# A change to a kernel

A Trainium2 kernel in raw Bass. Each change is traced through the code before it is run; then its result is given, and at the end why.

## The inputs

The reference program's inputs, by name, type and shape:

~~~text
x: float32 [3125, 256]
src: int32 [53125]
dst: int32 [53125]
edge_type_4: int32 [53125]
L0_gnn_W: float32 [256, 256]
L0_gnn_a_l: float32 [1, 4, 64]
L0_gnn_a_r: float32 [1, 4, 64]
L0_ffn_attention_mask: float32 [8, 1, 1, 256]
L0_ffn_wr: float32 [256, 1]
L0_ffn_br: float32 [1]
L0_ffn_w1: float32 [256, 1024]
L0_ffn_b1: float32 [1024]
L0_ffn_w2: float32 [1024, 256]
L0_ffn_b2: float32 [256]
L1_gnn_self_W: float32 [256, 256]
L1_gnn_self_b: float32 [256]
L1_gnn_rel_W: float32 [4, 256, 256]
L1_ffn_router_w: float32 [8, 256]
L1_ffn_w1: float32 [8, 256, 256]
L1_ffn_b1: float32 [8, 256]
L1_ffn_w2: float32 [8, 256, 256]
L1_ffn_b2: float32 [8, 256]
~~~

## The kernel

This version passes the check below. Parts that the changes do not touch are left out, as marked.

~~~python
from contextlib import ExitStack
import concourse.bass as bass
from concourse import mybir
ALU = mybir.AluOpType
ACT = mybir.ActivationFunctionType
AX = mybir.AxisListType.X
F32 = mybir.dt.float32
F16 = mybir.dt.float16
BF16 = mybir.dt.bfloat16
I32 = mybir.dt.int32
U16 = mybir.dt.uint16
ENG = mybir.EngineType
RMAX = bass.bass_isa.ReduceOp.max
N = 3125
E = 53125
D = 256
NP = 125
NT = N // NP
EC = E // NP
HEADS = 4
# ... lines 21 to 29 left out
PAIRS = (E + NT * (PAIR - 1)) // PAIR
COLS = 2 * PAIRS
GRP = 8
GROUPS = COLS // GRP
TILES_B = (E + NT * 127) // 128
GROUPS_B = (TILES_B + GRP - 1) // GRP
COLS_B = GROUPS_B * GRP
QUADS = GRP // 2
DEEP = 3
# ... lines 39 to 44 stand in the diff
U5 = 5
SPANS = ((0, 112), (112, NP))
STORE = 16 * len(SPANS)
SETS = NT // U5
SPLIT = ((0, 375), (375, 250))
BIG = 12582912.0
LOW = 2048
CHAINS = 25
PSTEPS = EC // CHAINS
# ... lines 54 to 56 left out
MOE_TILES = (2 * N + EXP * 127) // 128
MOE_BODY = 14
MOE_HALF = MOE_BODY // 2
MOE_TURNS = MOE_TILES // MOE_BODY
W1B = 2 * D + D + 2
KTH = 32
assert GROUPS * GRP == COLS and COLS_B <= COLS and SORT_STEPS * SORT_N == EC and PSTEPS * CHAINS == EC
assert MOE_TURNS * MOE_BODY == MOE_TILES and 2 * SORT_STEPS < GROUPS
# ... lines 65 to 67 left out
    def up(self):
        self.n += 1
        return 1
class Floor:
    def __init__(self, nc, at):
        self.nc, self.at = nc, at
    def tile(self, name, shape, dt=F32):
        size = 2 if dt in (F16, BF16, U16) else 4
        for n in shape[1:]:
            size *= n
        t = self.nc.alloc_sbuf_tensor_at(name, list(shape), dt, offset=self.at)
        self.at += (size + 31) // 32 * 32
        assert self.at <= 229344, (name, self.at)
        return t
def build(nc, x, src, dst, etype, W, a_l, a_r, wr, br, w1, b1, w2, b2,
          self_W, self_b, rel_W, router, mw1, mb1, mw2, mb2, out):
    ctx = ExitStack()
    sem = lambda name: ctx.enter_context(nc.semaphore(name))
    sems = lambda name, n: [sem(f"{name}_{k}") for k in range(n)]
    ps = ctx.enter_context(nc.psum_tensor("ps", [128, 8, 512], F32))
# ... lines 88 to 99 stand in the diff
    gath = base.tile("gath", [128, RING, AW])
    hot_at = base.at
    hot = base.tile("hot", [128, RING, NP])
    stats = base.tile("stats", [NP, NT, 6])
    first_root = base.tile("first_root", [1, 1])
    mean, var, tmp25, rstd, nmr = (base.tile(n, [NP, NT]) for n in ("mean", "var", "tmp25", "rstd", "nmr"))
    xs = base.tile("xs", [NP, U5, D])
    xt = base.tile("xt", [128, U5, 2, NP])
    words = {"a": 1, "b": 2}
    unit, units, cols = {"a": PAIR, "b": 128}, {"a": PAIRS, "b": COLS_B}, {"a": COLS, "b": COLS_B}
    local = {g: base.tile(f"local_{g}", [128, cols[g]]) for g in "ab"}
    index = {g: base.tile(f"index_{g}", [128, cols[g]], I32) for g in "ab"}
    acc_at = {g: base.tile(f"acc_at_{g}", [1, units[g]], I32) for g in "ab"}
    hl_at = base.tile("hl_at", [1, PAIRS], I32)
    hl_parts = base.tile("hl_parts", [NP, NT * 3 * HEADS], BF16)
    gmax = base.tile("gmax", [128, HEADS])
    low = Floor(nc, base.at)
    keys = {g: low.tile(f"key_{g}", [NP, EC], I32) for g in "ab"}
    type_i = low.tile("type_i", [NP, EC], I32)
    w_cat = low.tile("w_cat", [128, 2, 264])
    w_t = low.tile("w_t", [128, 2, D])
    a_bd = low.tile("a_bd", [128, 2, 8])
    hbuf = low.tile("hbuf", [NP, U5, AW])
    hrl = low.tile("hrl", [128, NT, 2 * HEADS])
    hl_r = low.tile("hl_r", [NP, NT, HEADS])
    gm = low.tile("gm", [128, HEADS])
    plan = {g: low.tile(f"plan_{g}", [NP, 4, EC]) for g in "ab"}
    src_f, dst_f, typed_f, tmp_e = (low.tile(n, [NP, EC]) for n in ("src_f", "dst_f", "typed_f", "tmp_e"))
    tile_f, pos = ({g: low.tile(f"{n}_{g}", [NP, EC]) for g in "ab"} for n in ("tile_f", "pos"))
    local_f = low.tile("local_f", [NP, EC])
    key_f, oth_f = {"a": src_f, "b": dst_f}, {"a": dst_f, "b": typed_f}
    above_b, mark_b, unmark_b, ones_b = (low.tile(n, [128, 128], BF16) for n in ("above_b", "mark_b", "unmark_b", "ones_b"))
    early = Floor(nc, hot_at)
    totals = early.tile("totals", [1, NT, CHAINS])
    prefix = early.tile("prefix", [1, NT * CHAINS + 1])
    bases = early.tile("bases", [1, NT, CHAINS])
    cnt, whole, shift = (low.tile(n, [1, NT]) for n in ("cnt", "whole", "shift"))
    ends = low.tile("ends", [1, 2, NT])
    end_col = low.tile("end_col", [NT, 2])
    reach = {g: early.tile(f"reach_{g}", [NT, units[g]]) for g in "ab"}
    unit_tile = low.tile("unit_tile", [1, COLS_B])
    assert early.at <= hot_at + 4 * RING * NP
    in_tile = {g: m.bitcast(BF16)[:, 0:NT * EC].rearrange("p (q e) -> p q e", e=EC) for g, m in (
        ("a", acc[:, :]), ("b", gath[0:NP, :, :].rearrange("p s c -> p (s c)")))}
# ... lines 144 to 149 stand in the diff
    hot_t = low.tile("hot_t", [NP, 2, GRP, 128], BF16)
    hle = low.tile("hle", [128, 2, GRP * HEADS])
    score = low.tile("score", [128, 2, 2, GRP * HEADS])
    expo = low.tile("expo", [128, 2, GRP * HEADS])
    mid = Floor(nc, base.at)
    wide = mid.tile("wide", [128, NT * D])
    self_s = mid.tile("self_s", [128, 2, D])
    sb_s = mid.tile("sb_s", [NP, D])
    moe_at = mid.at
# ... lines 159 to 170 left out
    assert b1_s_at >= low.at
# ... lines 172 to 189 left out
    dest_i, node_i = (end.tile(n, [128, MOE_TILES], I32) for n in ("dest_i", "node_i"))
# ... lines 191 to 195 left out
    at_w1, at_w2 = (end.tile(n, [1, MOE_TILES], I32) for n in ("at_w1", "at_w2"))
    slot, slot_row, slot_col, coef = (end.tile(n, [NP, 2, NT]) for n in ("slot", "slot_row", "slot_col", "coef"))
    y_buf = end.tile("y_buf", [128, MOE_BODY, D])
# ... lines 199 to 201 left out
    hot_er = acc[:, 0:NT * 128].bitcast(F16).rearrange("p (j r) -> p j r", r=128)
    hot_ec = wide[0:NP, 0:2 * NT * MOE_TILES].bitcast(F16).rearrange("p (k t v c) -> p k t v c", k=2, v=2, c=MOE_TILES)
    w1_flat = w1b[:, :, :].rearrange("p e n -> p (e n)")
    vector_step, scalar_step, pool_step = sem("vector_step"), sem("scalar_step"), sem("pool_step")
    vn, an, pn = Steps(), Steps(), Steps()
    pool_ready = sem("pool_ready")
    CONSTS, ABD, HRL, ACC0, GMAX, ACC1, ONES1, IOTAS = range(1, 9)
    src_in, dst_in, typ_in, w_in, a_in, x_in = (sem(n) for n in ("src_in", "dst_in", "typ_in", "w_in", "a_in", "x_in"))
    ffn_in, rel_in, moe_in = sem("ffn_in"), sem("rel_in"), sem("moe_in")
    tiles_marked, totals_made, bases_ready = sem("tiles_marked"), sem("totals_made"), sem("bases_ready")
    rank_made, rank_read = sem("rank_made"), sem("rank_read")
    ends_turned, reach_ready, reach_summed = sem("ends_turned"), sem("reach_ready"), sem("reach_summed")
    planned, slots_ready = sem("sorts_planned"), sem("slots_ready")
    var_ready, root_done, norm_ready = sem("var_ready"), sem("root_done"), sem("norm_ready")
    w_turned_p, w_turned_a, wa_made, wa_copied = (sem(n) for n in ("w_turned_p", "w_turned_a", "wa_made", "wa_copied"))
    x_normed, x_turned, xt_copied = sem("x_normed"), sem("x_turned"), sem("xt_copied")
    h_made, h_copied, rows_stored = sem("h_made"), sem("h_copied"), sems("rows_stored", U5)
    rows_hot = {g: sem(f"rows_hot_{g}") for g in "ab"}
    cols_hot = {g: sem(f"cols_hot_{g}") for g in "ab"}
# ... lines 221 to 226 stand in the diff
    picked, pick_summed, scored, exp_done = sem("picked"), sem("pick_summed"), sem("scored"), sem("exp_done")
    rows_weighed = sem("rows_weighed")
    summed = {g: sem(f"pairs_summed_{g}") for g in "ab"}
    added = {g: sem(f"pairs_added_{g}") for g in "ab"}
    acc_normed, x1_made, x_added, dotted = sem("acc_normed"), sem("x1_made"), sem("x_added"), sem("dotted")
    wcol_ready, wcol_turned, wrow_ready, w_stored, wall_in = (
        sem(n) for n in ("wcol_ready", "wcol_turned", "wrow_ready", "w_stored", "wall_in"))
    up_made, gelu_done, down_made, ffn_copied, b2_added, x2_made = (
        sem(n) for n in ("up_made", "gelu_done", "down_made", "ffn_copied", "b2_added", "x2_made"))
    y_made, y_copied = sem("y_made"), sem("y_copied")
    rel_hot, self_made, self_added = sem("rel_hot"), sem("self_made"), sem("self_added")
    rs_turned, rt_copied = sem("rs_turned"), sem("rt_copied")
    third_summed, third_relu, x3_made = sem("third_summed"), sem("third_relu"), sem("x3_made")
    logit_made, logit_copied, logit_ready, prob_exp = (sem(n) for n in ("logit_made", "logit_copied", "logit_ready", "prob_exp"))
    routed, route_made = sem("routed"), sem("route_made")
    er_col, er_tile, er_row, er_hot, nodes_made = (sem(n) for n in ("er_col", "er_tile", "er_row", "er_hot", "nodes_made"))
    moe_ready = sem("moe_ready")
    turned, first_done, second_done, gelu_e, rows_in, staged, y_done = (
        sem(n) for n in ("turned", "first_done", "second_done", "gelu_e", "rows_in", "staged", "y_done"))
    y_put = sems("y_put", MOE_BODY)
    y_in, combined, out_stored = sems("y_in", SETS), sem("combined"), sem("out_stored")
# ... lines 248 to 253 stand in the diff
    acc_cols = lambda t, n: acc[:, t * AW:t * AW + n]
    rows3 = lambda tile: tile.rearrange("p (s h) -> p s h", h=HEADS)
    b8 = lambda tile: tile[:, :].unsqueeze(2).to_broadcast([NP, NT, EXP])
    spread = lambda v, n: v.unsqueeze(len(v.shape)).to_broadcast([*v.shape, n])
    ALL = slice(0, NT)
    set_of = lambda i, n=1: slice(i * U5, (i + n) * U5)
    TURN = {"h": 0, "ffn": NT, "rel": 2 * NT, "self": 3 * NT, "moe": 4 * NT}
    def offsets(engine, table, at, n, top_value):
# ... lines 262 to 264 left out
    def setup_pool(p):
        p.memset(ones[:, :], 1.0).then_inc(pool_step, pn.up())
        p.wait_ge(pool_step, pn.n)
        for tile, op, cm in ((ident, ALU.is_equal, -1), (before, ALU.is_gt, -1), (upto, ALU.is_ge, -1), (lower, ALU.is_gt, 1)):
            p.affine_select(tile[:, :], ones[:, :], pattern=[[-cm, 128]], compare_op=op, fill=0.0, base=0, channel_multiplier=cm)
        for tile, n in ((iota_c, COLS), (iota_r, 128), (iota_n, 128)):
            p.iota(tile[:, :], [[1, n]], base=0, channel_multiplier=0, allow_small_or_imprecise_dtypes=True)
        p.memset(ones_b[:, :], 1.0)
        p.memset(prefix[:, 0:1], 0.0)
        p.memset(zeros_e[:, :], 0.0).then_inc(pool_ready, 1)
        p.memset(a_bd[:, :, :], 0.0).then_inc(pool_ready, 1)
        p.memset(hrl[:, :, :], -3.0e38).then_inc(pool_ready, 1)
    def setup_sync(s):
        ev = lambda v: v.rearrange("(p c) -> p c", c=EC)
        s.dma_start(keys["a"][:, :], ev(src)).then_inc(src_in, 16)
        s.dma_start(keys["b"][:, :], ev(dst)).then_inc(dst_in, 16)
        x_rows = x.rearrange("(t p) d -> p t d", p=NP)
        for lo, hi in SPANS:
            s.dma_start(xa[lo:hi, :, :], x_rows[lo:hi, :, :]).then_inc(x_in, 16)
# ... lines 284 to 289 stand in the diff
                            a[0, h, :].rearrange("(d o) -> d o", o=1)).then_inc(a_in, 16)
    def marks_vector(v):
        v.wait_ge(pool_ready, CONSTS)
        v.tensor_copy(above_b[:, :], before[:, :])
        v.tensor_scalar(mark_b[:, :], ident[:, :], MARK, None, ALU.mult).then_inc(vector_step, vn.up())
        v.wait_ge(vector_step, vn.n)
        v.tensor_tensor(mark_b[:, :], mark_b[:, :], above_b[:, :], ALU.add).then_inc(vector_step, vn.up())
        v.wait_ge(vector_step, vn.n)
        v.tensor_scalar(unmark_b[:, :], mark_b[:, :], -1.0, None, ALU.mult).then_inc(tiles_marked, 1)
# ... lines 299 to 302 left out
        v.wait_ge(vector_step, vn.n)
    def mark_tiles(v, g, lo, hi):
        for q in range(lo, hi):
            ins = v.tensor_scalar(in_tile[g][:, q, :], tile_f[g][:, :], float(q), None, ALU.is_equal)
        if hi == NT and lo < hi:
            ins.then_inc(tiles_marked, 1)
    def chain_bases(v, g, n):
        v.wait_ge(totals_made, n + 1)
        for h, (lo, m) in enumerate(CHAIN_HALVES):
# ... lines 312 to 318 stand in the diff
        last = prefix[:, 1:].rearrange("p (t j) -> p t j", j=CHAINS)
        v.tensor_tensor(cnt[:, :], last[:, :, CHAINS - 1], first[:, :, 0], ALU.subtract).then_inc(vector_step, vn.up())
        v.wait_ge(vector_step, vn.n)
        v.tensor_scalar(whole[:, :], cnt[:, :], 1.0 / unit[g], (unit[g] - 1) / 2 / unit[g], ALU.mult, ALU.add).then_inc(vector_step, vn.up())
        v.wait_ge(vector_step, vn.n)
        v.tensor_scalar(whole[:, :], whole[:, :], BIG, BIG, ALU.add, ALU.subtract).then_inc(vector_step, vn.up())
        v.wait_ge(vector_step, vn.n)
        v.tensor_tensor_scan(ends[:, n, :], whole[:, :], zeros_e[0:1, 0:NT], -MARK / unit[g], ALU.add, ALU.add).then_inc(vector_step, vn.up())
        v.wait_ge(vector_step, vn.n)
        v.tensor_tensor(shift[:, :], ends[:, n, :], whole[:, :], ALU.subtract).then_inc(vector_step, vn.up())
        v.wait_ge(vector_step, vn.n)
        v.scalar_tensor_tensor(shift[:, :], shift[:, :], float(unit[g]), first[:, :, 0], ALU.mult, ALU.subtract).then_inc(vector_step, vn.up())
        v.wait_ge(vector_step, vn.n)
        v.tensor_tensor(bases[:, :, :], first, shift[:, :].unsqueeze(2).to_broadcast([1, NT, CHAINS]), ALU.add).then_inc(bases_ready, 1)
    def chain_totals(t, g, n):
# ... lines 334 to 336 left out
        for h, (lo, m) in enumerate(CHAIN_HALVES):
            for i in range(PSTEPS):
                ins = t.matmul(ps[0:1, 4 + h, 0:NT * m], ones_b[0:NP, 0:1], in_tile[g][:, :, i * CHAINS + lo:i * CHAINS + lo + m],
                               start=(i == 0), stop=(i == PSTEPS - 1))
        ins.then_inc(totals_made, 1)
    def rank_edges(t, g, n):
# ... lines 343 to 345 left out
        for i in range(PSTEPS):
            for h, (lo, m) in enumerate(CHAIN_HALVES):
                at = lambda k: in_tile[g][:, :, k * CHAINS + lo:k * CHAINS + lo + m]
# ... lines 349 to 354 left out
    def read_rank(v, g, n, i):
        for h, (lo, m) in enumerate(CHAIN_HALVES):
            v.wait_ge(rank_made, 2 * (PSTEPS * n + i) + h + 1)
            v.tensor_reduce(pos[g][:, i * CHAINS + lo:i * CHAINS + lo + m],
                            ps[0:NP, 4 + h, 0:NT * m].rearrange("p (t j) -> p j t", j=m), AX, ALU.max).then_inc(rank_read, 1)
    def finish_places(v, g, n):
        v.wait_ge(rank_read, 2 * PSTEPS * (n + 1))
        row, column = plan[g][:, 0, :], plan[g][:, 1, :]
        v.tensor_scalar(column, pos[g][:, :], 1.0 / 128, -63.5 / 128, ALU.mult, ALU.add)
        v.scalar_tensor_tensor(local_f[:, :], tile_f[g][:, :], -float(NP), key_f[g][:, :], ALU.mult, ALU.add).then_inc(vector_step, vn.up())
        v.wait_ge(vector_step, vn.n)
        v.tensor_scalar(column, column, BIG, BIG, ALU.add, ALU.subtract).then_inc(vector_step, vn.up())
        v.wait_ge(vector_step, vn.n)
        v.scalar_tensor_tensor(row, column, -128.0, pos[g][:, :], ALU.mult, ALU.add).then_inc(vector_step, vn.up())
    def finish_words(v):
        low_bits, high_bits = plan["a"][:, 2, :], plan["a"][:, 3, :]
        v.tensor_scalar(high_bits.bitcast(I32), local_f[:, :], 2.0 * 2 ** 23, 4.0 * 2 ** 23, ALU.mult, ALU.add)
        v.tensor_scalar(tmp_e[:, :], oth_f["a"][:, :], float(LOW), 15.0 * LOW, ALU.is_ge, ALU.mult).then_inc(vector_step, vn.up())
        v.wait_ge(vector_step, vn.n)
# ... lines 374 to 379 stand in the diff
        v.wait_ge(vector_step, vn.n)
        v.tensor_scalar(tmp_e[:, :], tmp_e[:, :], BIG, BIG, ALU.add, ALU.subtract).then_inc(vector_step, vn.up())
        v.wait_ge(vector_step, vn.n)
        v.scalar_tensor_tensor(pay2, tmp_e[:, :], -float(LOW), oth_f["b"][:, :], ALU.mult, ALU.add)
        v.scalar_tensor_tensor(pay1, tmp_e[:, :], 128.0, local_f[:, :], ALU.mult, ALU.add).then_inc(vector_step, vn.up())
        v.wait_ge(vector_step, vn.n)
        v.tensor_scalar(pay1, pay1, 1.0, None, ALU.add).then_inc(planned, 1)
    def unit_tiles_tensor(t):
        t.wait_ge(rank_read, 4 * PSTEPS)
# ... lines 389 to 400 left out
    def unit_tiles_vector(v):
        for n, g in enumerate("ab"):
            v.wait_ge(reach_summed, n + 1)
            tiles = unit_tile[:, 0:units[g]]
            v.tensor_scalar(tiles, ps[0:1, 4 + n, 0:units[g]], float(NT - 1), None, ALU.min).then_inc(vector_step, vn.up())
            v.wait_ge(vector_step, vn.n)
            if g == "a":
                v.tensor_scalar(hl_at[:, :], tiles, float(3 * HEADS), None, ALU.mult)
            v.tensor_scalar(acc_at[g][:, :], tiles, float(AW), None, ALU.mult).then_inc(vector_step, vn.up())
# ... lines 410 to 435 left out
    def h_steps_scalar(a):
        a.wait_ge(norm_ready, 1)
        for step in range(NT + 2):
# ... lines 439 to 450 left out
            if t >= 0:
# ... lines 452 to 455 left out
                if t == 0:
                    a.wait_ge(pool_ready, HRL)
                a.copy(hrl[0:NP, t, :], ps[0:NP, 2 + t % 2, D:264]).then_inc(h_copied, 1)
            yield
    def h_weights_tensor(t_eng):
        t_eng.wait_ge(pool_ready, CONSTS)
# ... lines 462 to 497 left out
    def rows_hot_step(v, g, i, c):
# ... lines 499 to 502 left out
        at = i * SORT_N + lo
        numbers = iota_r[0:NP, :] if g == "a" else iota_p[0:NP, :]
        v.tensor_tensor(hot_r[:, lo:hi, :], numbers.unsqueeze(1).to_broadcast([NP, n, 128]),
                        plan[g][:, 0, at:at + n].unsqueeze(2).to_broadcast([NP, n, 128]), ALU.is_equal).then_inc(rows_hot[g], 1)
    def col_hot_step(v, g, i, c, j):
# ... lines 508 to 510 left out
        at = i * SORT_N + j
        if g == "a":
            ins = v.tensor_scalar(hot_of[g][:, j, 0:cols[g]], iota_c[0:NP, 0:cols[g]], plan[g][:, 1, at:at + 1], plan[g][:, 3, at:at + 1],
                                  ALU.is_equal, ALU.mult)
        else:
            ins = v.tensor_scalar(hot_of[g][:, j, 0:cols[g]], iota_c[0:NP, 0:cols[g]], plan[g][:, 1, at:at + 1], None, ALU.is_equal)
# ... lines 517 to 524 left out
    def weigh_step(a, g, i, c):
# ... lines 526 to 528 left out
        for j in range(*CHUNKS[c]):
            at = i * SORT_N + j
            for k in range(words[g]):
                ins = a.mul(pay[:, k, j, :], hot_r[:, j, :], plan[g][:, 2 + k, at:at + 1])
# ... lines 533 to 538 left out
                ins = t.matmul(ps[:, 6 + k, 0:cols[g]], pay[:, k, j, :], hot_of[g][:, j, 0:cols[g]], start=False, stop=False, skip_group_check=True)
        ins.then_inc(moved[g], 1)
    def open_sort(t, g):
        for k in range(words[g]):
            t.matmul(ps[:, 6 + k, 0:COLS], zeros_e[0:NP, 0:128], iota_c[0:NP, :], start=True, stop=False, skip_group_check=True)
    def close_sort(t, g):
        for k in range(words[g]):
            ins = t.matmul(ps[:, 6 + k, 0:COLS], zeros_e[0:NP, 0:128], iota_c[0:NP, :], start=False, stop=True, skip_group_check=True)
        ins.then_inc(sort_closed, 1)
# ... lines 548 to 554 stand in the diff
        v.tensor_scalar(local["a"][:, :], local_i, -2.0, None, ALU.add).then_inc(vector_step, vn.up())
        v.wait_ge(vector_step, vn.n)
        v.tensor_scalar(index["a"][:, :], word.bitcast(I32), 20, LOW, ALU.logical_shift_right, ALU.bitwise_and)
        v.tensor_scalar(word.bitcast(I32), word.bitcast(I32), 13, LOW - 1, ALU.logical_shift_right, ALU.bitwise_and).then_inc(vector_step, vn.up())
        v.wait_ge(vector_step, vn.n)
        v.tensor_tensor(index["a"][:, :], index["a"][:, :], word.bitcast(I32), ALU.bitwise_or).then_inc(slots_ready, 1)
    def unpack_pays(v):
        high, low_s, high_s = hi_s[:, 0:COLS_B], ps[:, 7, 0:COLS_B], ps[:, 6, 0:COLS_B]
        v.wait_ge(sort_closed, 2)
        v.tensor_scalar(high, high_s, 1.0 / 128, -(NP / 2) / 128, ALU.mult, ALU.add).then_inc(vector_step, vn.up())
        v.wait_ge(vector_step, vn.n)
        v.tensor_scalar(high, high, BIG, BIG, ALU.add, ALU.subtract).then_inc(vector_step, vn.up())
        v.wait_ge(vector_step, vn.n)
        v.scalar_tensor_tensor(index["b"][:, :], high, float(LOW), low_s, ALU.mult, ALU.add)
        v.scalar_tensor_tensor(local["b"][:, :], high, -128.0, high_s, ALU.mult, ALU.add).then_inc(vector_step, vn.up())
# ... lines 570 to 577 stand in the diff
        v.tensor_copy(dst_f[:, :], keys["b"][:, :])
        v.wait_ge(src_in, 16)
        v.tensor_copy(src_f[:, :], keys["a"][:, :]).then_inc(vector_step, vn.up())
        v.wait_ge(vector_step, vn.n)
        tile_numbers(v, "a")
        mark_tiles(v, "a", 0, NT)
        v.wait_ge(typ_in, 16)
        v.tensor_copy(tmp_e[:, :], type_i[:, :]).then_inc(vector_step, vn.up())
        v.wait_ge(vector_step, vn.n)
        v.scalar_tensor_tensor(typed_f[:, :], tmp_e[:, :], float(N), src_f[:, :], ALU.mult, ALU.add)
# ... lines 588 to 595 left out
        norm_scale(v, 1, ALL)
        for i in range(PSTEPS):
            mark_tiles(v, "b", NT * i // PSTEPS, NT * (i + 1) // PSTEPS)
            read_rank(v, "a", 0, i)
        finish_places(v, "a", 0)
        finish_words(v)
        chain_bases(v, "b", 1)
        for i in range(PSTEPS):
            read_rank(v, "b", 1, i)
# ... lines 605 to 611 stand in the diff
            if i == 0:
                reach_vector(v)
            if i == 1:
                unit_tiles_vector(v)
        unpack_words(v)
        parts = hl_parts[:, :].rearrange("p (t h c) -> p t h c", t=NT, h=HEADS)
        hl = hrl[0:NP, :, HEADS:]
        v.wait_ge(h_copied, NT)
        v.tensor_copy(parts[:, :, :, 0], hl).then_inc(vector_step, vn.up())
# ... lines 621 to 625 left out
        v.tensor_tensor(hl_r[:, :, :], hl_r[:, :, :], parts[:, :, :, 1], ALU.subtract).then_inc(vector_step, vn.up())
        v.wait_ge(vector_step, vn.n)
        v.tensor_copy(parts[:, :, :, 2], hl_r[:, :, :]).then_inc(parts_ready, 1)
        v.tensor_reduce(gm[:, :], hrl[:, :, 0:HEADS].rearrange("p t h -> p h t"), AX, ALU.max).then_inc(gm_ready, 1)
    def front_scalar(a):
        a.wait_ge(pool_ready, CONSTS)
        norm_root(a, 1, ALL)
        h_weights_scalar(a)
        steps = h_steps_scalar(a)
# ... lines 635 to 641 stand in the diff
    def front_tensor(t):
        t.wait_ge(pool_ready, CONSTS)
        chain_totals(t, "a", 0)
        h_weights_tensor(t)
        rank_edges(t, "a", 0)
        chain_totals(t, "b", 1)
        steps = h_steps_tensor(t)
        for _ in range(H_FIRST):
            next(steps)
# ... lines 651 to 657 stand in the diff
            if i == 0:
                unit_tiles_tensor(t)
        close_sort(t, "a")
    def gather_group(p, k, table, width, g):
        per = GRP * 128 // unit[g]
        for half in range(2):
            if k >= DEEP:
                p.wait_ge(summed[g], per * (k - DEEP) + per // 2 * (half + 1))
            for s in range(half * 4, half * 4 + 4):
                col = k * GRP + s
                p.indirect_dma_start(gath[:, ring(k) + s, 0:width], None, table,
                                     bass.IndirectOffsetOnAxis(ap=index[g][:, col:col + 1], axis=0)
                                     ).then_inc(s_gath[ring(k) + s], 16)
    def attention_pool(p):
        p.wait_ge(gm_ready, 1)
        p.partition_all_reduce(gmax[:, :], gm[:, :], 128, RMAX).then_inc(pool_ready, 1)
# ... lines 674 to 676 left out
        for k in range(GROUPS):
            gather_group(p, k, h_tab, AW, "a")
    def one_hots(v, k, g, ready):
        if k >= DEEP:
            v.wait_ge(summed[g], GRP * 128 // unit[g] * (k - DEEP + 1))
        at = local[g][:, k * GRP:(k + 1) * GRP]
        v.tensor_tensor(hot[:, ring(k):ring(k) + GRP, :], iota_p[:, 0:NP].unsqueeze(1).to_broadcast([128, GRP, NP]),
                        at.unsqueeze(2).to_broadcast([128, GRP, NP]), ALU.is_equal).then_inc(ready, 1)
    def add_unit(v, g, q, offset, width):
# ... lines 686 to 688 left out
        at = acc[:, bass.ds(offset, width)]
        v.tensor_tensor(at, at, ps[0:NP, 4 + q % 2, 0:width], ALU.add).then_inc(added[g], 1)
    def sum_unit(t, g, k, j, width):
# ... lines 692 to 695 left out
        for e in range(n):
            s = ring(k) + n * j + e
            ins = t.matmul(ps[0:NP, 4 + q % 2, 0:width], hot[:, s, :], gath[:, s, 0:width], start=(e == 0), stop=(e == n - 1))
        ins.then_inc(summed[g], 1)
    def attention_vector(v):
        hr_max = gmax[:, :].unsqueeze(1).to_broadcast([128, GRP, HEADS])
        v.wait_ge(slots_ready, 1)
        v.wait_ge(pool_ready, GMAX)
        v.tensor_copy(iota_p, iota_n[:, :]).then_inc(vector_step, vn.up())
        v.wait_ge(vector_step, vn.n)
        for k in range(2):
            one_hots(v, k, "a", hot_ready)
        for k in range(GROUPS):
            g, lo = k % 2, ring(k)
            steps = hot_steps(v, "b", k // 2, k % 2) if k < 2 * SORT_STEPS else iter(())
            v.wait_ge(picked, k + 1)
            v.tensor_reduce(hle[:, g, :], ps[:, 2, 0:GRP * 12].rearrange("p (s c) -> p s c", c=3), AX, ALU.add).then_inc(pick_summed, 1)
            next(steps, None)
# ... lines 714 to 720 stand in the diff
            v.scalar_tensor_tensor(score[:, g, :, :], score[:, g, :, :], SLOPE, score[:, g, :, :], ALU.mult, ALU.max).then_inc(vector_step, vn.up())
            next(steps, None)
            v.wait_ge(vector_step, vn.n)
            v.tensor_tensor(expo[:, g, :], score[:, g, 0, :], score[:, g, 1, :], ALU.subtract).then_inc(scored, 1)
            for _ in range(3):
                next(steps, None)
            v.wait_ge(exp_done, k + 1)
            for half in range(2):
                rows = gath[:, lo + 4 * half:lo + 4 * half + 4, 0:D].rearrange("p s (h d) -> p s h d", h=HEADS)
                by = weight_p(g)[:, 4 * half:4 * half + 4, :]
                v.tensor_tensor(rows, rows, by.unsqueeze(3).to_broadcast([128, 4, HEADS, HD]), ALU.mult).then_inc(rows_weighed, 1)
            if k + 2 < GROUPS:
# ... lines 733 to 735 left out
            if k % LOAD == 0:
                acc_off = offsets(ENG.DVE, acc_at["a"], QUADS * k, QUADS * min(LOAD, GROUPS - k), (NT - 1) * AW)
            for j in range(QUADS):
                add_unit(v, "a", QUADS * k + j, acc_off[QUADS * (k % LOAD) + j], AW)
            if k == 2 * SORT_STEPS - 1:
                unpack_pays(v)
    def copy_hots(a, k):
        for half in range(2):
            a.wait_ge(hot_turned, 2 * k + half + 1)
            a.copy(hot_t[:, k % 2, half * 4:half * 4 + 4, :], ps[0:NP, half, :].rearrange("p (s e) -> p s e", s=4)).then_inc(hot_copied, 1)
    def attention_scalar(a):
        for k in range(2):
            copy_hots(a, k)
        for k in range(GROUPS):
            lo = ring(k)
# ... lines 751 to 753 left out
            if k < 2 * SORT_STEPS:
                weigh_step(a, "b", k // 2, k % 2)
            if k + 2 < GROUPS:
                a.wait_ge(picked, k + 1)
                copy_hots(a, k + 2)
    def turn_hots(t, k):
        t.wait_ge(hot_ready, k + 1)
        for half in range(2):
            if k:
                t.wait_ge(hot_copied, 2 * (k - 1) + half + 1)
            for s in range(4):
                ins = t.transpose(ps[0:NP, half, s * 128:(s + 1) * 128], hot[:, ring(k) + half * 4 + s, :], ident[:, :])
            ins.then_inc(hot_turned, 1)
    def attention_tensor(t):
# ... lines 768 to 772 left out
        for k in range(-1, GROUPS):
            n = k + 1
            if n < GROUPS:
                if n % LOAD == 0:
                    hl_off = offsets(ENG.PE, hl_at, QUADS * n, QUADS * min(LOAD, GROUPS - n), (NT - 1) * 3 * HEADS)
# ... lines 778 to 780 left out
                for s in range(GRP):
                    ins = t.matmul(ps[:, 2, s * 12:s * 12 + 12], hot_t[:, n % 2, s, :],
                                   hl_parts[:, bass.ds(hl_off[QUADS * (n % LOAD) + s // 2], 12)], start=True, stop=True)
# ... lines 784 to 786 left out
            for half in range(2):
                t.wait_ge(rows_weighed, 2 * k + half + 1)
                for j in range(2 * half, 2 * half + 2):
                    sum_unit(t, "a", k, j, AW)
            if k + 2 < GROUPS:
                turn_hots(t, k + 2)
            if k < 2 * SORT_STEPS:
                move_step(t, "b", k // 2, k % 2)
            if k == 2 * SORT_STEPS - 1:
# ... lines 796 to 824 left out
    def ffn_vector(v):
# ... lines 826 to 831 left out
        def divide(i):
            rows = acc3[:, set_of(i), 0:D].rearrange("p t (h d) -> p t h d", h=HEADS)
            v.tensor_tensor(rows, rows, dinv[:, set_of(i), :].unsqueeze(3).to_broadcast([NP, U5, HEADS, HD]), ALU.mult).then_inc(acc_normed, 1)
# ... lines 835 to 919 left out
    def ffn_scalar(a):
# ... lines 921 to 932 left out
        for i in range(SETS):
            for c in range(HC):
                for half, (lo, n) in enumerate(SPLIT):
                    m = 16 * i + 2 * c + half
# ... lines 937 to 956 left out
    def ffn_tensor(t_eng):
        def turn(t):
# ... lines 959 to 963 left out
            for k in range(2):
                ins = t_eng.transpose(ffn_turn(t)[:, k * NP:(k + 1) * NP], acc[:, t * AW + k * 128:t * AW + (k + 1) * 128], ident[0:NP, 0:NP])
# ... lines 966 to 969 left out
        for i in range(SETS):
            for c in range(HC):
                for half, (lo, n) in enumerate(SPLIT):
                    m = 16 * i + 2 * c + half
# ... lines 974 to 1005 left out
    def table_pool(p):
        p.wait_ge(norm_ready, 5)
        p.memset(acc[:, :], 0.0).then_inc(pool_ready, 1)
        p.memset(gath[:, :, D:AW], 1.0).then_inc(pool_ready, 1)
    def table_tensor(t_eng):
        t_eng.wait_ge(rel_in, 16 * 6)
        for step in range(NT + 1):
# ... lines 1013 to 1016 left out
            if t >= 0:
# ... lines 1018 to 1021 left out
                for half in range(2):
                    for k in range(2):
                        ins = t_eng.matmul(ps[0:NP, b + half, :], xt[:, t % U5, k, :],
                                           rel_s[:, k, 2 * half:2 * half + 2, :].rearrange("p r d -> p (r d)"), start=(k == 0), stop=(k == 1))
# ... lines 1026 to 1062 left out
    def relation_pool(p):
# ... lines 1064 to 1066 left out
        for k in range(GROUPS_B):
            gather_group(p, k, y_tab, D, "b")
    def relation_vector(v):
        v.wait_ge(slots_ready, 2)
        v.wait_ge(pool_ready, ONES1)
# ... lines 1072 to 1075 left out
        for k in range(GROUPS_B):
# ... lines 1077 to 1092 left out
    def relation_tensor(t):
        t.wait_ge(pool_ready, ONES1)
        for k in range(GROUPS_B):
            if k < NT:
                t.wait_ge(x_normed, TURN["self"] + k + 1)
                if k:
                    t.wait_ge(xt_copied, TURN["self"] + k)
                for c in range(2):
                    ins = t.transpose(ps[:, 0, c * NP:(c + 1) * NP], xs[:, 0, c * 128:(c + 1) * 128], ident[0:NP, 0:NP])
# ... lines 1102 to 1108 stand in the diff
                if k:
                    t.wait_ge(self_added, k)
                for c in range(2):
                    ins = t.matmul(ps[0:NP, 1, 0:D], xt[:, 0, c, :], self_s[:, c, :], start=(c == 0), stop=(c == 1))
                ins.then_inc(self_made, 1)
    def route_pool(p):
        p.iota(order[:, :, :], [[0, NT], [-1, EXP]], base=EXP, channel_multiplier=0, allow_small_or_imprecise_dtypes=True)
        p.iota(tile_id[:, :, :], [[KTH, 2], [1, NT]], base=0, channel_multiplier=0, allow_small_or_imprecise_dtypes=True)
        p.iota(dump[:, :], [[128, MOE_TILES]], base=2 * N + 2, channel_multiplier=1, allow_small_or_imprecise_dtypes=True)
        p.iota(row_id[:, :], [[1, 1]], base=1, channel_multiplier=1, allow_small_or_imprecise_dtypes=True).then_inc(pool_ready, 1)
# ... lines 1119 to 1191 left out
    def route_vector(v):
# ... lines 1193 to 1227 left out
        v.wait_ge(pool_ready, IOTAS)
# ... lines 1229 to 1268 left out
        for e in range(EXP):
            ins = v.tensor_tensor_scan(place[:, :, e], sel[:, :, e], zeros_e[0:NP, 0:NT], offs_e[:, e:e + 1], ALU.add, ALU.add)
        ins.then_inc(vector_step, vn.up())
        v.wait_ge(route_made, 4)
        v.tensor_scalar(tile_e[:, :], ps[0:1, 4, 0:MOE_TILES], float(EXP - 1), None, ALU.min).then_inc(vector_step, vn.up())
        v.wait_ge(vector_step, vn.n)
        v.tensor_scalar(at_w1[:, :], tile_e[:, :], float(W1B), None, ALU.mult)
# ... lines 1276 to 1278 left out
        v.tensor_reduce(slot[:, 1, :], place[:, :, :], AX, ALU.max)
        v.tensor_reduce(s1[:, :], place[:, :, :], AX, ALU.add).then_inc(vector_step, vn.up())
        v.wait_ge(vector_step, vn.n)
        v.tensor_tensor(slot[:, 0, :], s1[:, :], slot[:, 1, :], ALU.subtract).then_inc(vector_step, vn.up())
        v.wait_ge(vector_step, vn.n)
        v.tensor_scalar(slot_row[:, :, :], slot[:, :, :], 1.0 / 128, -63.5 / 128, ALU.mult, ALU.add).then_inc(vector_step, vn.up())
# ... lines 1285 to 1287 left out
        v.scalar_tensor_tensor(slot_row[:, :, :], slot_col[:, :, :], -128.0, slot[:, :, :], ALU.mult, ALU.add).then_inc(vector_step, vn.up())
# ... lines 1289 to 1295 left out
        v.tensor_tensor(sel[:, :, :], place[:, :, :], b8(slot[:, 1, :]), ALU.is_equal).then_inc(vector_step, vn.up())
# ... lines 1297 to 1304 left out
        tiles, rows = ps[:, 6, MOE_TILES:2 * MOE_TILES], ps[:, 6, 0:MOE_TILES]
        v.tensor_scalar(kth[:, :], tiles, float(KTH), None, ALU.is_ge).then_inc(vector_step, vn.up())
        v.wait_ge(vector_step, vn.n)
        v.scalar_tensor_tensor(node_f[:, :], kth[:, :], -float(KTH), tiles, ALU.mult, ALU.add).then_inc(vector_step, vn.up())
        v.wait_ge(vector_step, vn.n)
        v.scalar_tensor_tensor(node_f[:, :], node_f[:, :], float(NP), rows, ALU.mult, ALU.add).then_inc(vector_step, vn.up())
# ... lines 1311 to 1319 left out
    def moe_pool(p):
# ... lines 1321 to 1323 left out
        def gather_x(u):
            if u >= MOE_BODY:
                p.wait_ge(turned, u - MOE_BODY + 1)
            p.indirect_dma_start(gath[:, u % MOE_BODY, 0:D], None, xn_tab,
                                 bass.IndirectOffsetOnAxis(ap=node_i[:, u:u + 1], axis=0)).then_inc(s_gath[u % MOE_BODY], 16)
        for u in range(MOE_BODY):
            gather_x(u)
        for u in range(MOE_TILES):
            p.wait_ge(y_done, u + 1)
            p.indirect_dma_start(y_nodes, bass.IndirectOffsetOnAxis(ap=dest_i[:, u:u + 1], axis=0),
                                 y_buf[:, u % MOE_BODY, :], None).then_inc(y_put[u % MOE_BODY], 16)
            if u + MOE_BODY < MOE_TILES:
# ... lines 1336 to 1342 stand in the diff
            u = step
            if u < MOE_TILES:
                t.wait_ge(s_gath[u % MOE_BODY], moe_gathered(u))
                if u >= 2:
                    t.wait_ge(rows_in, u - 1)
                for k in range(2):
                    ins = t.transpose(ps[:, u % 2, k * 128:(k + 1) * 128], gath[:, u % MOE_BODY, k * 128:(k + 1) * 128], ident[:, :])
                ins.then_inc(turned, 1)
# ... lines 1351 to 1362 left out
            if u >= 0:
                if u % MOE_BODY == 0:
                    w2_at = offsets(ENG.PE, at_w2, u, MOE_BODY, (EXP - 1) * 2 * D)
# ... lines 1366 to 1368 left out
                for c in range(2):
                    ins = t.matmul(ps[:, 4 + u % 2, 0:D], hid_e[:, u % 2, c, :], mw2_s[:, bass.ds(w2_at[u % MOE_BODY] + c * D, D)],
                                   start=(c == 0), stop=(c == 1))
                ins.then_inc(second_done, 1)
    def moe_vector(v):
        v.wait_ge(moe_in, MOE_IN)
        at = {}
        for step in range(MOE_TILES + 2):
            u = step
            if u < MOE_TILES:
                if u % MOE_BODY == 0:
                    at[u // MOE_BODY] = offsets(ENG.DVE, at_w1, u, MOE_BODY, (EXP - 1) * W1B)
                if u >= 2:
                    v.wait_ge(first_done, u - 1)
                w1_at = at[u // MOE_BODY][u % MOE_BODY]
                v.tensor_copy(w1_now[:, u % 2, :, :].rearrange("p k n -> p (k n)"), w1_flat[:, bass.ds(w1_at, 2 * D)]).then_inc(staged, 1)
# ... lines 1385 to 1387 left out
            if u >= 0:
                v.wait_ge(second_done, u + 1)
                if u >= MOE_BODY:
                    v.wait_ge(y_put[u % MOE_BODY], 16 * (u // MOE_BODY))
                w1_at = at[u // MOE_BODY][u % MOE_BODY]
                v.tensor_tensor(y_buf[:, u % MOE_BODY, :], ps[:, 4 + u % 2, 0:D], w1_flat[:, bass.ds(w1_at + 2 * D, D)], ALU.add).then_inc(y_done, 1)
    def moe_scalar(a):
        a.wait_ge(moe_ready, 1)
        a.wait_ge(moe_in, MOE_IN)
        for u in range(MOE_TILES):
            if u % MOE_BODY == 0:
                b_at = offsets(ENG.Activation, at_w1, u, MOE_BODY, (EXP - 1) * W1B)
# ... lines 1400 to 1402 left out
            for c in range(2):
                ins = a.activation(hid_e[:, u % 2, c, :], ps[:, 2 + u % 2, c * 128:(c + 1) * 128], ACT.Gelu,
                                   bias=w1_flat[:, bass.ds(b_at[u % MOE_BODY] + 3 * D + c, 1)])
            ins.then_inc(gelu_e, 1)
    SET = U5 * 2 * D
    set_rows = [m.rearrange("p (t k d) -> p t k d", t=U5, k=2) for m in (
        acc[:, 0:SET], acc[:, SET:2 * SET], wide[0:NP, 0:SET], wide[0:NP, SET:2 * SET],
        gath[:, :, :].rearrange("p s c -> p (s c)")[0:NP, 0:SET])]
    def combine_loads(eng, sets):
        y_rows = y_nodes[0:2 * N, :].rearrange("(t p k) d -> p t k d", p=NP, k=2)
        eng.wait_ge(turned, MOE_TILES)
        for u in range(MOE_BODY):
# ... lines 1415 to 1433 left out
            for k in range(2):
                if k:
                    v.wait_ge(combined, 2 * t + 1)
                v.scalar_tensor_tensor(flat(xa, t), set_rows[i][:, u, k, :], coef[:, k, t:t + 1], flat(xa, t), ALU.mult, ALU.add
                                       ).then_inc(combined, 1)
    def combine_scalar(a):
        combine_loads(a, (1, 3))
    with ctx, nc.Block() as block:
        @block.sync
# ... lines 1443 to 1448 stand in the diff
            route_sync(s)
            combine_sync(s)
        @block.gpsimd
        def _(p):
            setup_pool(p)
            sort_a_pool(p)
            attention_pool(p)
            ffn_pool(p)
# ... lines 1457 to 1492 left out
def kernel(**inputs):
# ... lines 1494 to 1499 left out
    for name in _INS:
        a = _np.ascontiguousarray(inputs[name])
        arrays[f"in_{name}"] = a
        args.append(nc.dram_tensor(f"in_{name}", a.shape, _mybir.dt.from_np(a.dtype), kind="ExternalInput").ap())
    args.append(nc.dram_tensor("out_0", (N, D), F32, kind="ExternalOutput").ap())
# ... lines 1505 to 1507 left out
~~~

## The check

Each version is built for the chip and then run in the instruction-level simulator with its race detector on. The run must end, and the outputs must be finite and agree with the reference within bounds. A version can fail by a data race, a semaphore race, a deadlock, NaN or inf, wrong values, a read of memory that it has not written, or a refusal by the build. The simulator fills memory that was never written with NaN and refuses most reads of bytes that still belong to an earlier tile.

## Change 1, to the kernel above

~~~diff
--- before.py
+++ after.py
@@ -39,6 +39,8 @@
 RING = DEEP * GRP
 SORT_N = 17
 SORT_STEPS = EC // SORT_N
+A_STEPS = 18
+SENT = EC - A_STEPS * SORT_N
 CHUNKS = ((0, 9), (9, 17))
 LOAD = 4
 AW = 260
@@ -88,12 +90,13 @@
     h_tab = nc.dram_tensor("h_tab", [N, AW], F32, kind="Internal").ap()
     y_tab = nc.dram_tensor("y_tab", [REL * N, D], F32, kind="Internal").ap()
     w_tab = nc.dram_tensor("w_tab", [N], F32, kind="Internal").ap()
+    slot_tab = nc.dram_tensor("slot_tab", [128 * COLS, 1], F32, kind="Internal").ap()
     xn_tab = nc.dram_tensor("xn_tab", [N, D], F32, kind="Internal").ap()
     y_nodes = nc.dram_tensor("y_nodes", [2 * N + MOE_TILES * 128, D], F32, kind="Internal").ap()
     base = Floor(nc, 16512)
     ident, ones, before, upto, lower, iota_n = (base.tile(n, [128, 128]) for n in ("ident", "ones", "before", "upto", "lower", "iota_n"))
     iota_c, iota_r = base.tile("iota_c", [128, COLS], F16), base.tile("iota_r", [128, 128], F16)
-    zeros_e = base.tile("zeros_e", [128, NT * CHAINS], F16)
+    zeros_e = base.tile("zeros_e", [128, NT * CHAINS + 1], F16)
     xa = base.tile("xa", [NP, NT, D])
     acc = base.tile("acc", [NP, NT * AW])
     acc3 = acc[:, :].rearrange("p (t c) -> p t c", c=AW)
@@ -144,6 +147,8 @@
     hot_c = low.tile("hot_c", [NP, SORT_N, COLS], F16)
     hot_r = low.tile("hot_r", [NP, SORT_N, 128], F16)
     bits_a = low.tile("bits_a", [NP, EC], U16)
+    sent_word = low.tile("sent_word", [NP, SENT])
+    sent_to = low.tile("sent_to", [NP, SENT], I32)
     hot_of = {"a": hot_c[:, :, :].rearrange("p s c -> p (s c)").bitcast(BF16).rearrange("p (s c) -> p s c", c=COLS), "b": hot_c[:, :, :]}
     hi_s = low.tile("hi_s", [128, COLS])
     pay = low.tile("pay", [NP, 2, SORT_N, 128], F16)
@@ -221,6 +226,7 @@
     weighed = {g: sem(f"payloads_weighed_{g}") for g in "ab"}
     moved = {g: sem(f"columns_moved_{g}") for g in "ab"}
     sort_closed = sem("sort_closed")
+    slots_cleared, words_ready, words_back = (sem(n) for n in ("slots_cleared", "words_ready", "words_back"))
     parts_ready, gm_ready = sem("hl_parts_ready"), sem("gm_ready")
     s_gath = sems("gathered", RING)
     hot_ready, hot_turned, hot_copied = sem("hot_ready"), sem("hot_turned"), sem("hot_copied")
@@ -248,6 +254,7 @@
     iota_p = ps[:, 3, 0:128]
     weight_p = lambda g: ps[:, 3, 128 + 32 * g:160 + 32 * g].rearrange("p (s h) -> p s h", h=HEADS)
     ring = lambda k: (k % DEEP) * GRP
+    sent_by = lambda slot: len(range(slot, SENT, RING))
     fills = {"a": lambda k: k // DEEP + 1, "b": lambda k: len(range(k % DEEP, GROUPS, DEEP)) + k // DEEP + 1}
     matrix = lambda m: m.rearrange("(k p) n -> p k n", p=128)
     flat = lambda tile, t: tile[:, t, :]
@@ -284,6 +291,9 @@
         s.dma_start(type_i[:, :], ev(etype)).then_inc(typ_in, 16)
         s.dma_start(w_cat[:, :, 0:D], matrix(W)).then_inc(w_in, 16)
         s.wait_ge(pool_ready, ABD)
+        zeros, slots = zeros_e[:, 0:COLS].bitcast(F32), slot_tab.rearrange("(p c) o -> p (c o)", c=COLS)
+        for half in range(2):
+            s.dma_start(slots[:, half * (COLS // 2):(half + 1) * (COLS // 2)], zeros).then_inc(slots_cleared, 16)
         for h in range(HEADS):
             for k, a in ((0, a_r), (4, a_l)):
                 s.dma_start(a_bd[(h % 2) * HD:(h % 2 + 1) * HD, h // 2, k + h:k + h + 1],
@@ -312,7 +322,7 @@
             ins = v.tensor_copy(totals[:, :, lo:lo + m], ps[0:1, 4 + h, 0:NT * m].rearrange("p (t j) -> p t j", j=m))
         ins.then_inc(vector_step, vn.up())
         v.wait_ge(vector_step, vn.n)
-        v.tensor_tensor_scan(prefix[:, 1:], totals[:, :, :].rearrange("p t j -> p (t j)"), zeros_e[0:1, :], 0.0, ALU.add, ALU.add
+        v.tensor_tensor_scan(prefix[:, 1:], totals[:, :, :].rearrange("p t j -> p (t j)"), zeros_e[0:1, 0:NT * CHAINS], 0.0, ALU.add, ALU.add
                              ).then_inc(vector_step, vn.up())
         v.wait_ge(vector_step, vn.n)
         first = prefix[:, 0:NT * CHAINS].rearrange("p (t j) -> p t j", j=CHAINS)
@@ -374,6 +384,10 @@
         v.scalar_tensor_tensor(bits_a[:, :], oth_f["a"][:, :], 15.0 * 1024, tmp_e[:, :], ALU.add, ALU.add).then_inc(vector_step, vn.up())
         v.wait_ge(vector_step, vn.n)
         v.tensor_copy(low_bits, bits_a[:, :].bitcast(F16)).then_inc(planned, 1)
+        v.wait_ge(planned, 1)
+        v.tensor_tensor(sent_word[:, :], low_bits[:, EC - SENT:], high_bits[:, EC - SENT:], ALU.mult)
+        v.scalar_tensor_tensor(sent_to[:, :], plan["a"][:, 0, EC - SENT:], float(COLS), plan["a"][:, 1, EC - SENT:], ALU.mult, ALU.add
+                               ).then_inc(words_ready, 1)
     def finish_pays(v):
         pay1, pay2 = plan["b"][:, 2, :], plan["b"][:, 3, :]
         v.tensor_scalar(tmp_e[:, :], oth_f["b"][:, :], 1.0 / LOW, -(LOW - 1) / 2 / LOW, ALU.mult, ALU.add).then_inc(vector_step, vn.up())
@@ -548,7 +562,8 @@
     def unpack_words(v):
         word, local_i = hi_s[:, :], index["a"][:, :]
         v.wait_ge(sort_closed, 1)
-        v.tensor_copy(word, ps[:, 6, 0:COLS]).then_inc(vector_step, vn.up())
+        v.wait_ge(words_back, 16)
+        v.tensor_tensor(word, word, ps[:, 6, 0:COLS], ALU.add).then_inc(vector_step, vn.up())
         v.wait_ge(vector_step, vn.n)
         v.tensor_scalar(local_i, word.bitcast(I32), 24, 127, ALU.logical_shift_right, ALU.bitwise_and).then_inc(vector_step, vn.up())
         v.wait_ge(vector_step, vn.n)
@@ -570,8 +585,20 @@
         v.wait_ge(vector_step, vn.n)
         v.tensor_scalar(local["b"][:, :], local["b"][:, :], -1.0, None, ALU.add).then_inc(slots_ready, 1)
     def sort_a_pool(p):
-        p.wait_ge(planned, 1)
-        p.memset(acc[:, :], 0.0).then_inc(pool_ready, 1)
+        p.wait_ge(words_ready, 1)
+        p.wait_ge(slots_cleared, 32)
+        for c in range(SENT):
+            if c >= RING:
+                p.wait_ge(s_gath[c % RING], 16 * (c // RING))
+            p.indirect_dma_start(slot_tab, bass.IndirectOffsetOnAxis(ap=sent_to[:, c:c + 1], axis=0),
+                                 sent_word[:, c:c + 1], None).then_inc(s_gath[c % RING], 16)
+            if c == SENT // 2:
+                p.memset(acc[:, :], 0.0).then_inc(pool_ready, 1)
+    def words_sync(s):
+        rows = slot_tab.rearrange("(p c) o -> p (c o)", c=COLS)
+        for u in range(RING):
+            s.wait_ge(s_gath[u], 16 * sent_by(u))
+        s.dma_start(hi_s[:, :], rows).then_inc(words_back, 16)
     def front_vector(v):
         marks_vector(v)
         v.wait_ge(dst_in, 16)
@@ -605,7 +632,7 @@
         finish_places(v, "b", 1)
         finish_pays(v)
         v.wait_ge(planned, 2)
-        for i in range(SORT_STEPS):
+        for i in range(A_STEPS):
             for c in range(2):
                 for _ in hot_steps(v, "a", i, c):
                     pass
@@ -635,7 +662,7 @@
         for _ in range(H_FIRST):
             next(steps)
         a.wait_ge(planned, 1)
-        for i in range(SORT_STEPS):
+        for i in range(A_STEPS):
             for c in range(2):
                 weigh_step(a, "a", i, c)
                 next(steps, None)
@@ -651,7 +678,7 @@
         rank_edges(t, "b", 1)
         t.wait_ge(planned, 2)
         open_sort(t, "a")
-        for i in range(SORT_STEPS):
+        for i in range(A_STEPS):
             for c in range(2):
                 move_step(t, "a", i, c)
                 next(steps, None)
@@ -714,7 +741,7 @@
             v.wait_ge(pick_summed, k + 1)
             v.tensor_tensor(rows3(score[:, g, 1, :]), rows3(hle[:, g, :]), hr_max, ALU.add)
             for s in range(lo, lo + GRP):
-                v.wait_ge(s_gath[s], 16 * fills["a"](k))
+                v.wait_ge(s_gath[s], 16 * (sent_by(s) + fills["a"](k)))
             v.tensor_tensor(rows3(score[:, g, 0, :]), rows3(hle[:, g, :]), gath[:, lo:lo + GRP, D:AW], ALU.add).then_inc(vector_step, vn.up())
             next(steps, None)
             v.wait_ge(vector_step, vn.n)
@@ -1102,7 +1129,7 @@
                 ins.then_inc(x_turned, 1)
             t.wait_ge(rel_hot, k + 1)
             for j in range(GRP):
-                t.wait_ge(s_gath[ring(k) + j], 16 * fills["b"](k))
+                t.wait_ge(s_gath[ring(k) + j], 16 * (sent_by(ring(k) + j) + fills["b"](k)))
                 sum_unit(t, "b", k, j, D + 1)
             if k < NT:
                 t.wait_ge(xt_copied, TURN["self"] + k + 1)
@@ -1336,7 +1363,7 @@
                 gather_x(u + MOE_BODY)
     def moe_gathered(u):
         group = u % MOE_BODY // GRP
-        return 16 * (len(range(group, GROUPS, DEEP)) + len(range(group, GROUPS_B, DEEP)) + u // MOE_BODY + 1)
+        return 16 * (sent_by(u % MOE_BODY) + len(range(group, GROUPS, DEEP)) + len(range(group, GROUPS_B, DEEP)) + u // MOE_BODY + 1)
     def moe_tensor(t):
         t.wait_ge(moe_ready, 1)
         for step in range(MOE_TILES + 2):
@@ -1443,6 +1470,7 @@
         def _(s):
             setup_sync(s)
             h_sync(s)
+            words_sync(s)
             ffn_sync(s)
             table_sync(s)
             relation_sync(s)
~~~

### Trace

1. The diff, hunk by hunk.
 - Constants: A_STEPS = 18, SENT = 425 - 306 = 119.
 - DRAM: `slot_tab` [128*COLS, 1]. `zeros_e` grows from 625 to 626 F16 columns.
 - SBUF: `sent_word` F32 and `sent_to` I32, both [125, 119].
 - Semaphores `slots_cleared`, `words_ready`, `words_back`; helper `sent_by`.
 - setup_sync: two clearing DMAs into `slot_tab`.
 - chain_bases: the scan's `zeros_e` operand is sliced.
 - finish_words: two vector instructions after a wait.
 - unpack_words: the bank 6 copy becomes an add onto `hi_s`.
 - sort_a_pool: 119 scatters with the `acc` memset among them; new words_sync.
 - front_vector, front_scalar and front_tensor: 25 steps become 18.
 - Three `s_gath` waits gain `sent_by`. words_sync is called after h_sync.

2. Sizes. GRP*128//unit["a"] must be the 4 units (QUADS) of a group, so PAIR is 256. PAIRS = 59500//256 = 232, COLS = 464, GROUPS = 58. `slot_tab` has 59392 rows.

3. `zeros_e`. Is the F32 view legal? 464 F16 columns are 232 F32, and the row of 626 F16 is 313 whole words; with 625 it would not have been. Each half is 464//2 = 232 columns, matching `zeros`. The halves cover 0..231 and 232..463, so every cell is written. The memset covers all 626 columns and raises pool_ready to 1; sync waits for ABD = 2, after it on the same queue. The scan takes 0:625 against `prefix[:, 1:]`, also 625. Closed.

4. Space in bytes. base ends at 133536, counting `zeros_e` at 1280 both before and after. low then adds keys 3456, type_i 1728, w_cat 2112, w_t 2048, a_bd 64, hbuf 5216, hrl 800, hl_r 416, gm 32, plan 13632, four edge tiles 6912, tile_f and pos 6912, local_f 1728, BF16 marks 1024, small rows 640, unit_tile 1760, giving 182016. hot_c 15776, hot_r 4352, bits_a 864, the new pair 960, hi_s 1856, pay 8704, hot_t 4096, hle 256, score 512 and expo 256 end at 219648. The limit is 229344, so the floor fits. `assert b1_s_at >= low.at` now needs 219648 where 218688 sufficed; the lines setting `b1_s_at` are left out. This stays an unseen risk.

5. The scattered words. Is `low_bits * high_bits` the same number that the matmul forms? `high_bits` is a float with biased exponent 2*local+4 and zero mantissa. `low_bits` is an fp16 value with exponent field 15 or 16, ten mantissa bits and a sign. The product is exact in fp32, with biased exponent from 4 to 253: no subnormal, no overflow. The sorted path multiplies the same two columns through `pay` and `hot_of["a"]`. Closed on value.

6. Their inputs. `tensor_copy(low_bits, ...)` raises `planned` to 1 and `v.wait_ge(planned, 1)` follows, so the same-engine read-after-write that the Trainium skill's VectorE page warns of is guarded. `high_bits`, row and column precede the vector_step waits in finish_words. `words_ready` sits on the second new instruction; `sent_word` is written by the one before it on the strict FIFO Vector queue. The second `planned` increment comes later, from finish_pays, so the wait for 1 is met only by its own producer.

7. Addresses. `sent_to` = row*464 + column. row is compared with `iota_r` (0..127) and column with `iota_c` (0..463), both from base 0, so partition row, column column is the same cell as in bank 6. The maximum is 127*464 + 463 = 59391, exact in fp32 and inside the table. Each edge has its own position, so indices in one DMA do not repeat, which the DMA page demands of a scatter. Edge columns 0..305 go through 18*17 sort columns and 306..424 through the scatter: no overlap and no gap.

8. Pool loop. c = 0..23 issue with no wait. c = 24 waits s_gath[0] >= 16. c = 59 waits s_gath[11] >= 32, then the memset of `acc` follows. c = 118 waits s_gath[22] >= 64. Each semaphore has one scatter in flight. Does the memset hit `in_tile["a"]` while read? `words_ready` follows finish_places("a"), which waits rank_read 2*PSTEPS, after the last rank matmul of "a". pool_ready still goes 4 then 5, so ACC0 and GMAX keep their numbers.

9. Clear against scatter. `p.wait_ge(slots_cleared, 32)` is the sum of both DMAs, so no partial count can pass. Concurrent scatters write distinct cells; `y_nodes` is scattered in the same fashion.

10. words_sync. sent_by(0) = 5 (0, 24, 48, 72, 96), sent_by(22) = 5 (to 118), sent_by(23) = 4; 23*5 + 4 = 119. Waits are for 80 and 64, the full counts. Could a gather's increments on the same semaphore fill 80 early? attention_pool starts with `p.wait_ge(gm_ready, 1)`. gm_ready is raised in front_vector after unpack_words, which waits `words_back` 16, whose DMA is issued only after all 24 waits. The gathers are therefore after them. No semaphore race.

11. Read-back. `hi_s[:, :]` is [128, 464] and the source is [128, 464]. Before this nothing printed touches `hi_s` under low. The vector add takes one SBUF and one PSUM tensor, so it obeys the one-PSUM-input rule of the PSUM page. Scattered cells meet 0 in bank 6 and sorted cells meet 0 in the table, and x + 0 keeps the bits. Empty cells give 0 and local -2, as before. The in-place order is elementwise. The next op waits vector_step.

12. Bank 6 reuse. The "b" sort opens bank 6 in attention_tensor; its opening lines are left out. Only vector events after the old copy could have ordered that opening, and the new add stands at the same place in the queue. unpack_pays reuses `hi_s` later on the same engine.

13. Shortened loops. Is h work left undone? h_steps_scalar yields NT + 2 = 27 times; the loop offers at least 18*2 = 36 calls plus H_FIRST, and the tensor loop offers likewise. All h rows are thus produced before close_sort, so h_sync can finish and sync reaches words_sync. Nothing in those h steps waits for words_back. The calls at i == 0 and i == 1 still occur. No cycle.

14. Counts of "a" against "b". moved, rows_hot and the rest are held per g, so "b" restarts at its own zero. `hot_r`, `hot_c` and `pay` are free for "b" because vector has waited `sort_closed` 1, behind all 36 "a" move steps on PE. The waits inside the step bodies are left out; one fixed at 2*SORT_STEPS for "a" would hang, but no printed line shows one.

15. Later s_gath waits. Attention k = 0, slot 0: 16*(5+1) = 96. k = 57, slot 0 (ring 0): 16*(5+20) = 400. Relation k = 0: 16*(5+20+1) = 416. MoE u = 0: 16*(5+20+19+0+1) = 720, where len(range(0, 55, 3)) = 19. Slot 23 uses 4. All agree with the increments, and the DMA page's need for full multiples of 16 per buffer is kept.

16. Weighing. No printed line leads to a failure. The riskiest new access is the read of `slot_tab` into `hi_s`, with semaphores shared between scatters and gathers; it is closed by the full-count waits in words_sync and by gm_ready coming after words_back. What remains is the unseen `b1_s_at` assertion, the hidden step waits, and builder acceptance of a one-element-row scatter on 125 partitions. The forecast is a pass.

Verdict before the run: it passes the check (chance of passing: 82 in 100).

### Result

The version passed the check. It also gave the right result on a Trainium2 chip.

## Why change 1 passed

A near version failed with a semaphore race:

~~~text
SemaphoreRace: Pool (I-591) waits for semaphore $151 words_sent >= 16, which can be met by Pool (I-543) (incremented it to 16) and also by Pool (I-588) (incremented it to 256): on hardware the wait may pass after either.
~~~

From that version to this one (the hunks that bear on the fault; 2 others are left out):

~~~diff
--- before.py
+++ after.py
@@ -42,5 +42,4 @@
 A_STEPS = 18
 SENT = EC - A_STEPS * SORT_N
-SENT_AHEAD = 16
 CHUNKS = ((0, 9), (9, 17))
 LOAD = 4
@@ -228,5 +227,5 @@
     moved = {g: sem(f"columns_moved_{g}") for g in "ab"}
     sort_closed = sem("sort_closed")
-    slots_cleared, words_ready, words_sent, words_back = (sem(n) for n in ("slots_cleared", "words_ready", "words_sent", "words_back"))
+    slots_cleared, words_ready, words_back = (sem(n) for n in ("slots_cleared", "words_ready", "words_back"))
     parts_ready, gm_ready = sem("hl_parts_ready"), sem("gm_ready")
     s_gath = sems("gathered", RING)
@@ -256,4 +255,5 @@
     weight_p = lambda g: ps[:, 3, 128 + 32 * g:160 + 32 * g].rearrange("p (s h) -> p s h", h=HEADS)
     ring = lambda k: (k % DEEP) * GRP
+    sent_by = lambda slot: len(range(slot, SENT, RING))
     fills = {"a": lambda k: k // DEEP + 1, "b": lambda k: len(range(k % DEEP, GROUPS, DEEP)) + k // DEEP + 1}
     matrix = lambda m: m.rearrange("(k p) n -> p k n", p=128)
@@ -589,13 +589,14 @@
         p.wait_ge(slots_cleared, 32)
         for c in range(SENT):
-            if c >= SENT_AHEAD:
-                p.wait_ge(words_sent, 16 * (c - SENT_AHEAD + 1))
+            if c >= RING:
+                p.wait_ge(s_gath[c % RING], 16 * (c // RING))
             p.indirect_dma_start(slot_tab, bass.IndirectOffsetOnAxis(ap=sent_to[:, c:c + 1], axis=0),
-                                 sent_word[:, c:c + 1], None).then_inc(words_sent, 16)
+                                 sent_word[:, c:c + 1], None).then_inc(s_gath[c % RING], 16)
             if c == SENT // 2:
                 p.memset(acc[:, :], 0.0).then_inc(pool_ready, 1)
     def words_sync(s):
         rows = slot_tab.rearrange("(p c) o -> p (c o)", c=COLS)
-        s.wait_ge(words_sent, 16 * SENT)
+        for u in range(RING):
+            s.wait_ge(s_gath[u], 16 * sent_by(u))
         s.dma_start(hi_s[:, :], rows).then_inc(words_back, 16)
     def front_vector(v):
@@ -741,5 +742,5 @@
             v.tensor_tensor(rows3(score[:, g, 1, :]), rows3(hle[:, g, :]), hr_max, ALU.add)
             for s in range(lo, lo + GRP):
-                v.wait_ge(s_gath[s], 16 * fills["a"](k))
+                v.wait_ge(s_gath[s], 16 * (sent_by(s) + fills["a"](k)))
             v.tensor_tensor(rows3(score[:, g, 0, :]), rows3(hle[:, g, :]), gath[:, lo:lo + GRP, D:AW], ALU.add).then_inc(vector_step, vn.up())
             next(steps, None)
~~~

The easiest place to break is the completion count of the 119 scatters. The near version put all of them on `words_sent` and allowed `SENT_AHEAD` = 16 in flight. At c = 16 Pool waited for `words_sent` >= 16. The message says that I-543, incrementing to 16, or I-588, incrementing to 256, can meet that wait. These are likely the scatters c = 0 and c = 15, since 256 = 16*16.

The DMA page gives the rule: 16 engines finish independently, so two DMAs in flight on one semaphore can fill each other's count, and each in-flight slot needs its own where a wait counts only some of the DMAs in flight.

The passing version increments `s_gath[c % RING]` and first waits `16 * (c // RING)`. Scatter 24 therefore waits for scatter 0's full 16, and no semaphore has two scatters open. `words_sync` waits for `16 * sent_by(u)` on all 24 semaphores, 80 for slots 0 to 22 and 64 for slot 23, before reading `slot_tab`.

Sharing `s_gath` with the later gathers adds a second risk. `attention_pool` waits for `gm_ready`, which Vector raises after `unpack_words` has waited for `words_back`, and that DMA follows all 24 waits. The attention waits carry the offset `sent_by(s)`, so k = 0 on slot 0 waits for 96 rather than 16.

The trace in hindsight. The forecast was right. Steps 8 and 10 decided it: one open scatter per semaphore, and gathers held back by `gm_ready` behind `words_back`. The recount agrees: 23*5 + 4 = 119 scatters, 219648 bytes, waits of 96, 400, 416 and 720. Step 2 inferred PAIR = 256 from `QUADS`. Steps 12 and 14 rested on left-out lines for the opening of the "b" sort and the waits inside the step bodies. The simulator pass settles for the checker the `b1_s_at` assertion, those hidden waits and the builder's acceptance of the scatter; the right result on the chip is a separate observation of that run.

To carry over. When a change issues many indirect DMAs with several in flight, check that each in-flight slot has its own semaphore and waits for its full multiple of 16, unless each wait counts every DMA in flight on the semaphore that is not ordered after that wait or after the increments which that wait counts. When such a semaphore is borrowed from a later phase, check that the phase's increments are ordered after the last borrowed wait, or after the increments which that wait counts, and that its waits carry the added count.
